# A change to a kernel

A Trainium2 kernel in Tile. Each change is traced through the code before it is run; then its result is given, and at the end why.

## The inputs

From the reference program:

~~~python
kernel_name = 'mk_perceiver_d1_seqx_r2_420c5b'
~~~

The reference program's inputs, by name, type and shape:

~~~text
x: float32 [8, 64, 512]
ctx_1024: float32 [8, 1601, 512]
L0_xattn_Wq: float32 [512, 512]
L0_xattn_Wk: float32 [512, 512]
L0_xattn_Wv: float32 [512, 512]
L0_xattn_gru_wih: float32 [1536, 512]
L0_xattn_gru_whh: float32 [1536, 512]
L0_xattn_gru_bih: float32 [1536]
L0_xattn_gru_bhh: float32 [1536]
L0_xattn_slot_norm_w: float32 [512]
L0_xattn_input_norm_w: float32 [512]
L0_attn_Wqkv: float32 [1536, 512]
L0_attn_bqkv: float32 [1536]
L0_attn_Wo: float32 [512, 512]
L0_attn_bo: float32 [512]
L0_ffn_router_w: float32 [512, 8]
L0_ffn_router_b: float32 [8]
L0_ffn_routed_w1: float32 [8, 512, 256]
L0_ffn_routed_w3: float32 [8, 512, 256]
L0_ffn_routed_w2: float32 [8, 256, 512]
L0_ffn_shared_w1: float32 [2, 512, 256]
L0_ffn_shared_w3: float32 [2, 512, 256]
L0_ffn_shared_w2: float32 [2, 256, 512]
~~~

## The kernel

This version passes the check below.

~~~python
from contextlib import ExitStack
import concourse.bass as bass
import concourse.tile as tile
from concourse import mybir
from concourse.bass import ts
from concourse.masks import make_identity
from concourse._compat import with_exitstack
F32 = mybir.dt.float32
I32 = mybir.dt.int32
AF = mybir.ActivationFunctionType
ALU = mybir.AluOpType
AX = mybir.AxisListType
P = 128
D = 512
DC = D // P
B, S = 8, 64
NPAIR = B * S // P
M = 1601
MT = 12
TAIL = M - MT * P
NMT = MT + 1
ITERS = 3
HEADS, HD = 16, 32
E, E_SH, HF = 8, 2, 256
RSQRT_SEED = 0x5F3759DF
@with_exitstack
def perceiver_kernel(
    ctx: ExitStack,
    tc: tile.TileContext,
    x, ctxp, wq, wk, wv, wihT, whhT, bih, bhh, snw, inw,
    wqkvT, bqkv, woT, bo,
    rw, rb, w1, w3, w2, sw1, sw3, sw2,
    out,
):
    nc = tc.nc
    const = ctx.enter_context(tc.tile_pool(name="const", bufs=1))
    big = ctx.enter_context(tc.tile_pool(name="big", bufs=19))
    tails = ctx.enter_context(tc.tile_pool(name="tails", bufs=2))
    small = ctx.enter_context(tc.tile_pool(name="small", bufs=3))
    ps = ctx.enter_context(tc.tile_pool(name="ps", bufs=8, space=bass.MemoryType.PSUM))
    phase = ctx.enter_context(ExitStack())
    def phase_pool(name):
        phase.close()
        return phase.enter_context(tc.tile_pool(name=name, bufs=1, reuse_waits="tile"))
    def chunk(name):
        return big.tile([P, 2048], F32, tag="chunk", name=name)
    def chunk3(name, a=DC):
        return chunk(name).rearrange("p (a f) -> p a f", a=a)
    def bank(name):
        return ps.tile([P, 512], F32, tag="bank", name=name)
    copies = [0]
    def evacuate(dst, src):
        copies[0] += 1
        if copies[0] % 2:
            nc.vector.tensor_copy(dst, src)
        else:
            nc.scalar.copy(dst, src)
    def rsqrt(dst, v, n, name):
        nc.vector.tensor_scalar(
            dst.bitcast(I32), v.bitcast(I32), 1, None, ALU.logical_shift_right
        )
        nc.vector.tensor_scalar(
            dst.bitcast(I32), dst.bitcast(I32), -1.0, float(RSQRT_SEED), ALU.mult, ALU.add
        )
        t = small.tile([P, 16], F32, tag="newton", name=f"newton_{name}")[:, :n]
        for _ in range(4):
            nc.vector.tensor_mul(t, dst, dst)
            nc.vector.scalar_tensor_tensor(t, t, -0.5, v, ALU.mult, ALU.mult)
            nc.vector.scalar_tensor_tensor(dst, t, 1.5, dst, ALU.add, ALU.mult)
    ident = const.tile([P, P], F32, name="ident")
    make_identity(nc, ident)
    ones = const.tile([P, 1], F32, name="ones")
    nc.gpsimd.memset(ones, 1.0)
    def transpose4(src, name, rows=P):
        pt = bank(f"tr_{name}").rearrange("p (c m) -> p c m", c=DC)
        for c in range(DC):
            nc.tensor.transpose(pt[:, c, :rows], src[:rows, ts(c, P)], ident[:rows, :rows])
        return pt[:, :, :rows]
    xall = const.tile([P, NPAIR, D], F32, name="xall")
    nc.sync.dma_start(xall, x.rearrange("(t p) d -> p t d", p=P))
    def load_w(src, j, name, eng=None):
        t = chunk3(name)
        (eng or nc.scalar).dma_start(
            t, src[:, ts(j, 512)].rearrange("(c p) f -> p c f", p=P)
        )
        return t
    wq_s, wk_s, wv_s = (load_w(w, 0, n) for w, n in ((wq, "wq"), (wk, "wk"), (wv, "wv")))
    snw_s = const.tile([P, DC], F32, name="snw_s")
    inw_s = const.tile([P, DC], F32, name="inw_s")
    with nc.allow_non_contiguous_dma(reason="two short vectors onto partitions"):
        nc.gpsimd.dma_start(snw_s, snw.rearrange("(c p) -> p c", p=P))
        nc.gpsimd.dma_start(inw_s, inw.rearrange("(c p) -> p c", p=P))
    qscale = const.tile([P, DC], F32, name="qscale")
    nc.vector.tensor_scalar_mul(qscale, inw_s, float(D) ** -0.5)
    b_i = const.tile([P, 3 * D], F32, name="b_i")
    b_hn = const.tile([P, D], F32, name="b_hn")
    nc.gpsimd.dma_start(b_i, bih.partition_broadcast(P))
    nc.gpsimd.dma_start(b_hn, bhh[2 * D :].partition_broadcast(P))
    b_h = chunk("b_h")[:, : 2 * D]
    nc.gpsimd.dma_start(b_h, bhh[: 2 * D].partition_broadcast(P))
    nc.vector.tensor_add(b_i[:, : 2 * D], b_i[:, : 2 * D], b_h)
    def matmul4(dst, lhsT, rhs, start=True, stop=True):
        for c in range(DC):
            nc.tensor.matmul(
                dst, lhsT=lhsT(c), rhs=rhs(c),
                start=start and c == 0, stop=stop and c == DC - 1,
            )
    wqk = chunk3("wqk")
    for dc in range(DC):
        pw = bank(f"pwqk_{dc}")
        matmul4(pw, lambda c: wq_s[:, c, ts(dc, P)], lambda c: wk_s[:, c, :])
        nc.vector.tensor_scalar_mul(wqk[:, dc, :], pw, snw_s[:, dc : dc + 1])
    wvi = []
    for j in range(3):
        wih_s = load_w(wihT, j, f"wih_{j}")
        t = chunk3(f"wvi_{j}")
        for dc in range(DC):
            pw = bank(f"pwvi_{j}_{dc}")
            matmul4(pw, lambda c: wv_s[:, c, ts(dc, P)], lambda c: wih_s[:, c, :])
            nc.vector.tensor_scalar_mul(t[:, dc, :], pw, inw_s[:, dc : dc + 1])
        wvi.append(t)
    whh_s = [load_w(whhT, j, f"whh_{j}") for j in range(3)]
    def layernorm(src, name, n=1):
        mv = small.tile([P, NPAIR, 2], F32, tag="mv", name=f"mv_{name}")
        for i in range(n):
            st = small.tile([P, 6], F32, tag="bnst", name=f"bnst_{name}_{i}")
            nc.vector.bn_stats(st, src[:, i, :])
            nc.vector.bn_aggr(mv[:, i, :], st)
        v = small.tile([P, NPAIR], F32, tag="lnv", name=f"lnv_{name}")[:, :n]
        r = small.tile([P, NPAIR], F32, tag="lnr", name=f"lnr_{name}")[:, :n]
        nc.vector.tensor_scalar_add(v, mv[:, :n, 1], 1e-5)
        rsqrt(r, v, n, f"ln_{name}")
        return mv, r
    def normalised(dst, src, mv, r, i):
        nc.vector.tensor_scalar(
            dst, src, mv[:, i, 0:1], r[:, i : i + 1], ALU.subtract, ALU.mult
        )
    mv0, r0 = layernorm(xall, "in", NPAIR)
    work = phase_pool("slot_work")
    for t in range(NPAIR):
        pn, pnT = [], []
        for j in range(2):
            b = 2 * t + j
            rows = ctxp[b, : MT * P, :].rearrange("(p i) d -> p i d", i=MT)
            nat = []
            for k in range(3):
                c = chunk3(f"pn_{b}_{k}")
                nc.sync.dma_start(c, rows[:, 4 * k : 4 * k + 4, :])
                nat += [c[:, i, :] for i in range(4)]
            tl = tails.tile([P, D], F32, tag="tail", name=f"pn_{b}_tail")
            nc.gpsimd.memset(tl, 0.0)
            nc.sync.dma_start(tl[:TAIL, :], ctxp[b, MT * P :, :])
            nat.append(tl)
            ss = small.tile([P, NMT], F32, tag="pss", name=f"pss_{b}", bufs=2)
            for i in range(NMT):
                junk = work.tile([P, D], F32, tag="junk", name=f"junk_{b}_{i}")
                nc.scalar.activation(junk, nat[i], AF.Square, accum_out=ss[:, i : i + 1])
            nc.vector.tensor_scalar(ss, ss, 1.0 / D, 1e-6, ALU.mult, ALU.add)
            ri = small.tile([P, NMT], F32, tag="pri", name=f"pri_{b}", bufs=2)
            rsqrt(ri, ss, NMT, f"p_{b}")
            trT = [chunk3(f"pnT_{b}_{k}") for k in range(3)]
            trT.append(
                tails.tile([P, DC, P], F32, tag="tailT", name=f"pnT_{b}_tail")
            )
            tr = []
            for i in range(NMT):
                nc.vector.tensor_scalar_mul(nat[i], nat[i], ri[:, i : i + 1])
                dst = trT[i // 4][:, :, ts(i % 4, P)]
                evacuate(dst, transpose4(nat[i], f"p_{b}_{i}"))
                tr.append(dst)
            pn.append(nat)
            pnT.append(tr)
        slots = work.tile([P, D], F32, tag="slots", name=f"slots_{t}_0", bufs=2)
        normalised(slots, xall[:, t, :], mv0, r0, t)
        for it in range(ITERS):
            n = f"{t}_{it}"
            ss = small.tile([P, 1], F32, tag="sss", name=f"sss_{n}")
            junk = work.tile([P, D], F32, tag="junk", name=f"junk_{n}")
            nc.scalar.activation(junk, slots, AF.Square, accum_out=ss)
            nc.vector.tensor_scalar(ss, ss, 1.0 / D, 1e-6, ALU.mult, ALU.add)
            ri = small.tile([P, 1], F32, tag="sri", name=f"sri_{n}")
            rsqrt(ri, ss, 1, f"s_{n}")
            sn = work.tile([P, D], F32, tag="nat", name=f"sn_{n}", bufs=2)
            nc.vector.tensor_scalar_mul(sn, slots, ri)
            sT = work.tile([P, DC, P], F32, tag="sT", name=f"sT_{n}")
            nc.scalar.copy(sT, transpose4(slots, f"s_{n}"))
            snT = work.tile([P, DC, P], F32, tag="aT", name=f"snT_{n}", bufs=2)
            nc.vector.tensor_copy(snT, transpose4(sn, f"sn_{n}"))
            pq = bank(f"pq_{n}").rearrange("p (c m) -> p c m", c=DC)
            for dc in range(DC):
                matmul4(
                    pq[:, dc, :], lambda c: wqk[:, c, ts(dc, P)], lambda c: snT[:, c, :]
                )
            qT = work.tile([P, DC, P], F32, tag="qT", name=f"qT_{n}")
            nc.vector.tensor_mul(qT, pq, qscale.unsqueeze(2).to_broadcast([P, DC, P]))
            att = []
            for j in range(2):
                e = work.tile([P, NMT, S], F32, tag="wide", name=f"e_{n}_{j}", bufs=2)
                halves = ((0, 8), (8, NMT))
                scs = []
                for lo, hi in halves:
                    sc = bank(f"sc_{n}_{j}_{lo}").rearrange("p (i k) -> p i k", k=S)
                    for i in range(lo, hi):
                        matmul4(
                            sc[:, i - lo, :],
                            lambda c: pnT[j][i][:, c, :],
                            lambda c: qT[:, c, ts(j, S)],
                        )
                    scs.append(sc)
                mx = small.tile([P, NMT], F32, tag="mx", name=f"mx_{n}_{j}")
                for (lo, hi), sc in zip(halves, scs):
                    nc.vector.reduce_max(mx[:, lo:hi], sc[:, : hi - lo, :], axis=AX.X)
                    nc.vector.tensor_sub(
                        e[:, lo:hi, :], sc[:, : hi - lo, :],
                        mx[:, lo:hi].unsqueeze(2).to_broadcast([P, hi - lo, S]),
                    )
                    nc.scalar.activation(e[:, lo:hi, :], e[:, lo:hi, :], AF.Exp)
                sm = small.tile([P, NMT], F32, tag="sm", name=f"sm_{n}_{j}")
                nc.vector.reduce_sum(sm, e, axis=AX.X)
                nc.vector.reciprocal(sm, sm)
                nc.vector.tensor_mul(e, e, sm.unsqueeze(2).to_broadcast([P, NMT, S]))
                att.append(e)
            pr, pz, phn = (bank(f"{g}_{n}") for g in ("pr", "pz", "phn"))
            for j, pg in enumerate((pr, pz, phn)):
                matmul4(
                    pg, lambda c: sT[:, c, :], lambda c: whh_s[j][:, c, :], stop=j == 2
                )
            pu = bank(f"pu_{n}")
            pc = bank(f"pc_{n}")
            for i in range(NMT):
                k = P if i < MT else TAIL
                for j in range(2):
                    h = slice(j * S, (j + 1) * S)
                    nc.tensor.matmul(
                        pu[h, :], lhsT=att[j][:k, i, :], rhs=pn[j][i][:k, :],
                        start=i == 0, stop=i == MT,
                    )
                    nc.tensor.matmul(
                        pc[h, 0:1], lhsT=att[j][:k, i, :], rhs=ones[:k, :],
                        start=i == 0, stop=i == MT,
                    )
            cs = small.tile([P, 1], F32, tag="cs", name=f"cs_{n}")
            nc.vector.tensor_scalar_add(cs, pc[:, 0:1], 1e-6)
            nc.vector.reciprocal(cs, cs)
            upd = work.tile([P, D], F32, tag="nat", name=f"upd_{n}", bufs=2)
            nc.vector.tensor_scalar_mul(upd, pu, cs)
            uT = work.tile([P, DC, P], F32, tag="aT", name=f"uT_{n}", bufs=2)
            nc.vector.tensor_copy(uT, transpose4(upd, f"u_{n}"))
            pxn = bank(f"pxn_{n}")
            for j, pg in enumerate((pr, pz, pxn)):
                matmul4(
                    pg, lambda c: uT[:, c, :], lambda c: wvi[j][:, c, :], start=j == 2
                )
            rz = work.tile([P, 2, D], F32, tag="wide", name=f"rz_{n}", bufs=2)
            nn = work.tile([P, 2, D], F32, tag="wide", name=f"nn_{n}", bufs=2)
            u, v = nn[:, 0, :], nn[:, 1, :]
            nc.vector.tensor_add(u, phn, b_hn)
            nc.vector.tensor_add(rz[:, 0, :], pr, b_i[:, :D])
            nc.scalar.activation(rz[:, 0, :], rz[:, 0, :], AF.Tanh, scale=0.5)
            nc.vector.tensor_add(rz[:, 1, :], pz, b_i[:, D : 2 * D])
            nc.scalar.activation(rz[:, 1, :], rz[:, 1, :], AF.Tanh, scale=0.5)
            nc.vector.tensor_add(v, pxn, b_i[:, 2 * D :])
            nc.vector.scalar_tensor_tensor(u, rz[:, 0, :], 1.0, u, ALU.add, ALU.mult)
            nc.vector.scalar_tensor_tensor(v, u, 0.5, v, ALU.mult, ALU.add)
            nc.scalar.activation(v, v, AF.Tanh)
            nc.vector.tensor_sub(u, slots, v)
            nc.vector.scalar_tensor_tensor(u, rz[:, 1, :], 1.0, u, ALU.add, ALU.mult)
            slots = work.tile([P, D], F32, tag="slots", name=f"slots_{t}_{it + 1}", bufs=2)
            nc.vector.scalar_tensor_tensor(slots, u, 0.5, v, ALU.mult, ALU.add)
        nc.vector.tensor_add(xall[:, t, :], xall[:, t, :], slots)
    wqkv_s = [load_w(wqkvT, j, f"wqkv_{j}", nc.sync) for j in range(3)]
    wo_s = load_w(woT, 0, "wo", nc.sync)
    bqkv_b = chunk("bqkv_b")
    nc.sync.dma_start(bqkv_b[:, : 3 * D], bqkv.partition_broadcast(P))
    bo_b = bqkv_b[:, 3 * D :]
    nc.sync.dma_start(bo_b, bo.partition_broadcast(P))
    rw_s = const.tile([P, DC, E], F32, name="rw_s")
    nc.sync.dma_start(rw_s, rw.rearrange("(c p) e -> p c e", p=P))
    rb_b = const.tile([P, E], F32, name="rb_b")
    nc.sync.dma_start(rb_b, rb.partition_broadcast(P))
    work = phase_pool("attn_work")
    NI = 8
    A = 4
    scale = float(HD) ** -0.5
    mv1, r1 = layernorm(xall, "att", NPAIR)
    for tp in range(NPAIR // 2):
        psc = [
            bank(f"psc_{tp}_{q}").rearrange("p (i t) -> p i t", t=64) for q in range(4)
        ]
        vn = []
        for h in range(2):
            t = 2 * tp + h
            hx = work.tile([P, D], F32, tag="nat", name=f"ha_{t}")
            normalised(hx, xall[:, t, :], mv1, r1, t)
            hT = work.tile([P, DC, P], F32, tag="aT", name=f"haT_{t}")
            evacuate(hT, transpose4(hx, f"ha_{t}"))
            heads = chunk(f"heads_{t}")
            tr = []
            for j in range(3):
                pp = bank(f"pqkv_{t}_{j}")
                matmul4(pp, lambda c: hT[:, c, :], lambda c: wqkv_s[j][:, c, :])
                nat = work.tile([P, D], F32, tag="junk", name=f"qkv_{t}_{j}", bufs=2)
                nc.vector.tensor_add(nat, pp, bqkv_b[:, ts(j, D)])
                blk = work.tile([P, D], F32, tag="blk", name=f"qkvT_{t}_{j}", bufs=2)
                nc.vector.transpose(blk, nat)
                re = heads[:, ts(j, D)].rearrange("p (i g a) -> p i g a", i=NI, a=A)
                nc.gpsimd.tensor_copy(
                    re.rearrange("p i g a -> p g i a"),
                    blk.rearrange("p (g i a) -> p g i a", g=HEADS, a=A),
                )
                tr.append(re.rearrange("p i g a -> p i (g a)"))
            qT, kT, vT = tr
            for i in range(NI):
                for q in range(4):
                    r = slice(q * 32, (q + 1) * 32)
                    nc.tensor.matmul(
                        psc[q][h * 64 : h * 64 + 64, i, :],
                        lhsT=qT[r, i, :], rhs=kT[r, i, :], start=True, stop=True,
                    )
            pv = bank(f"pv_{t}").rearrange("p (i c) -> p i c", i=4)
            for ip in range(4):
                nc.tensor.transpose(
                    pv[:, ip, :],
                    vT[:, 2 * ip : 2 * ip + 2, :].rearrange("p i s -> p (i s)"),
                    ident,
                )
            v = work.tile([P, 4, P], F32, tag="vn", name=f"vn_{t}", bufs=2)
            evacuate(v, pv)
            vn.append(v)
        po = [
            bank(f"po_{tp}_{par}").rearrange("p (h s) -> p h s", h=2) for par in range(2)
        ]
        for q in range(4):
            mx = small.tile([P, NI], F32, tag="amx", name=f"amx_{tp}_{q}")
            nc.vector.reduce_max(mx, psc[q], axis=AX.X)
            e = work.tile([P, NI, 64], F32, tag="ae", name=f"ae_{tp}_{q}", bufs=2)
            nc.vector.tensor_sub(e, psc[q], mx.unsqueeze(2).to_broadcast([P, NI, 64]))
            nc.scalar.activation(e, e, AF.Exp, scale=scale)
            sm = small.tile([P, NI], F32, tag="asm", name=f"asm_{tp}_{q}")
            nc.vector.reduce_sum(sm, e, axis=AX.X)
            nc.vector.reciprocal(sm, sm)
            nc.vector.tensor_mul(e, e, sm.unsqueeze(2).to_broadcast([P, NI, 64]))
            pt = bank(f"pat_{tp}_{q}").rearrange("p (i s) -> p i s", i=4)
            for ip in range(4):
                nc.tensor.transpose(
                    pt[:, ip, :],
                    e[:, 2 * ip : 2 * ip + 2, :].rearrange("p i s -> p (i s)"),
                    ident,
                )
            eT = work.tile([P, 4, P], F32, tag="aeT", name=f"aeT_{tp}_{q}", bufs=2)
            evacuate(eT, pt)
            for ip in range(4):
                for h in range(2):
                    for par in range(2):
                        r = slice(par * 64, par * 64 + 64)
                        nc.tensor.matmul(
                            po[par][q * 32 : q * 32 + 32, h, ts(ip, 64)],
                            lhsT=vn[h][r, ip, ts(q, 32)],
                            rhs=eT[r, ip, ts(h, 64)],
                            start=True, stop=True,
                        )
        for h in range(2):
            t = 2 * tp + h
            oT = work.tile([P, HEADS, 4, 2, A], F32, tag="junk", name=f"oT_{t}", bufs=2)
            for par in range(2):
                nc.vector.tensor_copy(
                    oT[:, :, :, par, :].rearrange("p g i a -> p i g a"),
                    po[par][:, h, :].rearrange("p (i g a) -> p i g a", i=4, a=A),
                )
            on = work.tile([P, D], F32, tag="nat", name=f"on_{t}")
            nc.vector.transpose(on, oT.rearrange("p g i r a -> p (g i r a)"))
            onT = work.tile([P, DC, P], F32, tag="aT", name=f"onT_{t}")
            evacuate(onT, transpose4(on, f"on_{t}"))
            pp = bank(f"pwo_{t}")
            matmul4(pp, lambda c: onT[:, c, :], lambda c: wo_s[:, c, :])
            nc.gpsimd.tensor_add(xall[:, t, :], xall[:, t, :], bo_b)
            nc.vector.tensor_add(xall[:, t, :], pp, xall[:, t, :])
    work = phase_pool("ffn_work")
    NT = NPAIR * P
    hT = chunk3("hT")
    lg = small.tile([P, NPAIR, E], F32, tag="lg", name="lg", bufs=1)
    mv2, r2 = layernorm(xall, "ffn", NPAIR)
    for t in range(NPAIR):
        hx = work.tile([P, D], F32, tag="nat", name=f"hf_{t}")
        normalised(hx, xall[:, t, :], mv2, r2, t)
        evacuate(hT[:, :, ts(t, P)], transpose4(hx, f"hf_{t}"))
        pl = bank(f"pl_{t}")
        matmul4(pl[:, :E], lambda c: hT[:, c, ts(t, P)], lambda c: rw_s[:, c, :])
        nc.vector.tensor_add(lg[:, t, :], pl[:, :E], rb_b)
    def e_tile(name):
        return small.tile([P, NPAIR, E], F32, tag=name, name=name, bufs=1)
    def row(name):
        return small.tile([P, NPAIR], F32, tag=name, name=name, bufs=1)
    def wide(v):
        return v.unsqueeze(2).to_broadcast([P, NPAIR, E])
    rank = e_tile("rank")
    for e in range(E):
        nc.gpsimd.memset(rank[:, :, e : e + 1], float(E - e))
    hot, top = [], []
    left = lg
    for i in range(2):
        m = row(f"top{i}")
        nc.vector.reduce_max(m, left, axis=AX.X)
        o = e_tile(f"hot{i}")
        nc.vector.tensor_tensor(o, left, wide(m), ALU.is_equal)
        nc.vector.tensor_mul(o, o, rank)
        first = row(f"first{i}")
        nc.vector.reduce_max(first, o, axis=AX.X)
        nc.vector.tensor_tensor(o, o, wide(first), ALU.is_equal)
        hot.append(o)
        top.append(m)
        if i == 0:
            left = e_tile("left")
            nc.vector.scalar_tensor_tensor(left, o, -3.0e38, lg, ALU.mult, ALU.add)
    g1, g2 = row("g1"), row("g2")
    nc.vector.tensor_sub(g2, top[1], top[0])
    nc.scalar.activation(g2, g2, AF.Exp)
    nc.vector.tensor_scalar_add(g1, g2, 1.0)
    nc.vector.reciprocal(g1, g1)
    nc.vector.tensor_mul(g2, g2, g1)
    gates = e_tile("gates")
    nc.vector.tensor_mul(gates, hot[0], wide(g1))
    nc.vector.tensor_mul(hot[1], hot[1], wide(g2))
    nc.vector.tensor_add(gates, gates, hot[1])
    HC = HF // P
    experts = [(sw1, sw3, sw2, [0, 1], None)]
    experts += [(w1, w3, w2, [e], e) for e in range(E)]
    for wa, wb, wc, which, gate in experts:
        hidden = []
        for e in which:
            n = f"{'s' if gate is None else 'r'}{e}"
            up = chunk(f"up_{n}").rearrange("p (w c f) -> p w c f", w=2, c=DC)
            nc.sync.dma_start(up[:, 0], wa[e].rearrange("(c p) f -> p c f", p=P))
            nc.sync.dma_start(up[:, 1], wb[e].rearrange("(c p) f -> p c f", p=P))
            dn = chunk(f"dn_{n}")
            down = dn[:, :1024].rearrange("p (c f) -> p c f", c=HC)
            g = dn[:, 1024:].rearrange("p (c f) -> p c f", c=HC)
            nc.sync.dma_start(down, wc[e].rearrange("(c p) f -> p c f", p=P))
            for hc in range(HC):
                pa, pb = bank(f"pa_{n}_{hc}"), bank(f"pb_{n}_{hc}")
                matmul4(pa, lambda c: up[:, 0, c, ts(hc, P)], lambda c: hT[:, c, :])
                matmul4(pb, lambda c: up[:, 1, c, ts(hc, P)], lambda c: hT[:, c, :])
                th = work.tile([P, NT], F32, tag="ae", name=f"th_{n}_{hc}", bufs=2)
                nc.scalar.activation(th, pa, AF.Tanh, scale=0.5)
                nc.vector.scalar_tensor_tensor(th, th, 1.0, pa, ALU.add, ALU.mult)
                nc.vector.scalar_tensor_tensor(
                    g[:, hc, :], th, 0.5, pb, ALU.mult, ALU.mult
                )
                hidden.append((g[:, hc, :], down[:, hc, :]))
        for t in range(NPAIR):
            py = bank(f"py_{n}_{t}")
            for i, (g, down) in enumerate(hidden):
                nc.tensor.matmul(
                    py, lhsT=g[:, ts(t, P)], rhs=down,
                    start=i == 0, stop=i == len(hidden) - 1,
                )
            if gate is None:
                nc.vector.tensor_add(xall[:, t, :], py, xall[:, t, :])
            else:
                nc.vector.scalar_tensor_tensor(
                    xall[:, t, :], py, gates[:, t, gate : gate + 1], xall[:, t, :],
                    ALU.mult, ALU.add,
                )
            if gate == E - 1:
                nc.scalar.dma_start(out[ts(t, P), :], xall[:, t, :])
def kernel(**inputs):
    import numpy as np
    import concourse.bacc as bacc
    from concourse.bass_utils import run_bass_kernel_spmd as run
    given = {k: np.asarray(v) for k, v in inputs.items()}
    xa = {k[len("L0_xattn_"):]: v for k, v in given.items() if k.startswith("L0_xattn_")}
    at = {k[len("L0_attn_"):]: v for k, v in given.items() if k.startswith("L0_attn_")}
    ff = {k[len("L0_ffn_"):]: v for k, v in given.items() if k.startswith("L0_ffn_")}
    def by_kind(w):
        return np.moveaxis(w.reshape(HEADS, 3, HD, -1), 1, 0).reshape(w.shape)
    arrays = {
        "x": given["x"].reshape(B * S, D),
        "ctxp": given["ctx_1024"],
        "wq": xa["Wq"], "wk": xa["Wk"], "wv": xa["Wv"],
        "wihT": xa["gru_wih"].T, "whhT": xa["gru_whh"].T,
        "bih": xa["gru_bih"], "bhh": xa["gru_bhh"],
        "snw": xa["slot_norm_w"], "inw": xa["input_norm_w"],
        "wqkvT": by_kind(at["Wqkv"]).T, "bqkv": by_kind(at["bqkv"]),
        "woT": at["Wo"].T, "bo": at["bo"],
        "rw": ff["router_w"], "rb": ff["router_b"],
        "w1": ff["routed_w1"], "w3": ff["routed_w3"], "w2": ff["routed_w2"],
        "sw1": ff["shared_w1"], "sw3": ff["shared_w3"], "sw2": ff["shared_w2"],
    }
    arrays = {k: np.ascontiguousarray(v) for k, v in arrays.items()}
    nc = bacc.Bacc("TRN2", target_bir_lowering=False, num_devices=1)
    args = [
        nc.dram_tensor(f"in_{k}", v.shape, mybir.dt.from_np(v.dtype), kind="ExternalInput").ap()
        for k, v in arrays.items()
    ]
    out = nc.dram_tensor("out", (B * S, D), F32, kind="ExternalOutput").ap()
    with tile.TileContext(nc) as tc:
        perceiver_kernel(tc, *args, out)
    r = run(nc, [{f"in_{k}": v for k, v in arrays.items()}], core_ids=[0])
    return np.asarray(r.results[0]["out"]).reshape(B, S, D)
~~~

## The check

Each version is built for the chip and then run in the instruction-level simulator with its race detector on. The run must end, and the outputs must be finite and agree with the reference within bounds. A version can fail by a data race, a semaphore race, a deadlock, NaN or inf, wrong values, a read of memory that it has not written, or a refusal by the build. The simulator fills memory that was never written with NaN and refuses most reads of bytes that still belong to an earlier tile. Tile gives a tile its slot at its first write; tiles of one tag take their slots in the order in which the code first writes them, while other ready work may be reordered; a deadlock over slots is found when the kernel is built.

## Change 1, to the kernel above

~~~diff
--- before.py
+++ after.py
@@ -23,6 +23,9 @@
 HEADS, HD = 16, 32
 E, E_SH, HF = 8, 2, 256
 RSQRT_SEED = 0x5F3759DF
+GROUPS = ((0, 384), (384, 768), (768, 1152), (1152, M))
+GW = max(hi - lo for lo, hi in GROUPS)
+NATW = D + 1
 @with_exitstack
 def perceiver_kernel(
     ctx: ExitStack,
@@ -34,20 +37,24 @@
 ):
     nc = tc.nc
     const = ctx.enter_context(tc.tile_pool(name="const", bufs=1))
-    big = ctx.enter_context(tc.tile_pool(name="big", bufs=19))
-    tails = ctx.enter_context(tc.tile_pool(name="tails", bufs=2))
+    big = ctx.enter_context(tc.tile_pool(name="big", bufs=1))
     small = ctx.enter_context(tc.tile_pool(name="small", bufs=3))
-    ps = ctx.enter_context(tc.tile_pool(name="ps", bufs=8, space=bass.MemoryType.PSUM))
+    ps = ctx.enter_context(tc.tile_pool(name="ps", bufs=4, space=bass.MemoryType.PSUM))
+    dram = ctx.enter_context(
+        tc.tile_pool(name="dram", bufs=1, space=bass.MemoryType.DRAM)
+    )
     phase = ctx.enter_context(ExitStack())
     def phase_pool(name):
         phase.close()
         return phase.enter_context(tc.tile_pool(name=name, bufs=1, reuse_waits="tile"))
-    def chunk(name):
-        return big.tile([P, 2048], F32, tag="chunk", name=name)
-    def chunk3(name, a=DC):
-        return chunk(name).rearrange("p (a f) -> p a f", a=a)
-    def bank(name):
-        return ps.tile([P, 512], F32, tag="bank", name=name)
+    SLOTS = {"w": (7, 2048), "nat": (6, 4 * NATW), "ctxT": (4, DC * GW)}
+    def chunk(name, tag="w"):
+        bufs, width = SLOTS[tag]
+        return big.tile([P, width], F32, tag=tag, name=name, bufs=bufs)
+    def chunk3(name, tag="w", a=DC):
+        return chunk(name, tag)[:, :2048].rearrange("p (a f) -> p a f", a=a)
+    def bank(name, tag="ring"):
+        return ps.tile([P, 512], F32, tag=tag, name=name)
     copies = [0]
     def evacuate(dst, src):
         copies[0] += 1
@@ -62,29 +69,32 @@
         nc.vector.tensor_scalar(
             dst.bitcast(I32), dst.bitcast(I32), -1.0, float(RSQRT_SEED), ALU.mult, ALU.add
         )
-        t = small.tile([P, 16], F32, tag="newton", name=f"newton_{name}")[:, :n]
+        t = small.tile([P, 2 * NMT], F32, tag="newton", name=f"newton_{name}")[:, :n]
         for _ in range(4):
             nc.vector.tensor_mul(t, dst, dst)
             nc.vector.scalar_tensor_tensor(t, t, -0.5, v, ALU.mult, ALU.mult)
             nc.vector.scalar_tensor_tensor(dst, t, 1.5, dst, ALU.add, ALU.mult)
     ident = const.tile([P, P], F32, name="ident")
     make_identity(nc, ident)
-    ones = const.tile([P, 1], F32, name="ones")
-    nc.gpsimd.memset(ones, 1.0)
-    def transpose4(src, name, rows=P):
-        pt = bank(f"tr_{name}").rearrange("p (c m) -> p c m", c=DC)
+    def transpose4(src, name, rows=P, tag="ring"):
+        pt = bank(f"tr_{name}", tag).rearrange("p (c m) -> p c m", c=DC)
         for c in range(DC):
             nc.tensor.transpose(pt[:, c, :rows], src[:rows, ts(c, P)], ident[:rows, :rows])
         return pt[:, :, :rows]
     xall = const.tile([P, NPAIR, D], F32, name="xall")
-    nc.sync.dma_start(xall, x.rearrange("(t p) d -> p t d", p=P))
-    def load_w(src, j, name, eng=None):
-        t = chunk3(name)
-        (eng or nc.scalar).dma_start(
-            t, src[:, ts(j, 512)].rearrange("(c p) f -> p c f", p=P)
-        )
+    def queue(dst, src):
+        tc.keep_in_program_order(nc.sync.dma_start(dst, src))
+    def load_w(src, j, name, eng=None, dst=None):
+        t = chunk3(name) if dst is None else dst
+        issue = eng if eng is queue else eng.dma_start
+        issue(t, src[:, ts(j, 512)].rearrange("(c p) f -> p c f", p=P))
         return t
-    wq_s, wk_s, wv_s = (load_w(w, 0, n) for w, n in ((wq, "wq"), (wk, "wk"), (wv, "wv")))
+    setup = phase_pool("setup")
+    def temp_w(name):
+        return setup.tile([P, DC, D], F32, tag=name, name=name)
+    wq_s = load_w(wq, 0, "wq", nc.scalar, chunk3("wq", "nat"))
+    wk_s = load_w(wk, 0, "wk", nc.sync, chunk3("wk", "nat"))
+    wv_s = load_w(wv, 0, "wv", nc.scalar, temp_w("wv"))
     snw_s = const.tile([P, DC], F32, name="snw_s")
     inw_s = const.tile([P, DC], F32, name="inw_s")
     with nc.allow_non_contiguous_dma(reason="two short vectors onto partitions"):
@@ -92,13 +102,6 @@
         nc.gpsimd.dma_start(inw_s, inw.rearrange("(c p) -> p c", p=P))
     qscale = const.tile([P, DC], F32, name="qscale")
     nc.vector.tensor_scalar_mul(qscale, inw_s, float(D) ** -0.5)
-    b_i = const.tile([P, 3 * D], F32, name="b_i")
-    b_hn = const.tile([P, D], F32, name="b_hn")
-    nc.gpsimd.dma_start(b_i, bih.partition_broadcast(P))
-    nc.gpsimd.dma_start(b_hn, bhh[2 * D :].partition_broadcast(P))
-    b_h = chunk("b_h")[:, : 2 * D]
-    nc.gpsimd.dma_start(b_h, bhh[: 2 * D].partition_broadcast(P))
-    nc.vector.tensor_add(b_i[:, : 2 * D], b_i[:, : 2 * D], b_h)
     def matmul4(dst, lhsT, rhs, start=True, stop=True):
         for c in range(DC):
             nc.tensor.matmul(
@@ -107,19 +110,19 @@
             )
     wqk = chunk3("wqk")
     for dc in range(DC):
-        pw = bank(f"pwqk_{dc}")
+        pw = bank(f"pwqk_{dc}", ("ring", "gate")[dc % 2])
         matmul4(pw, lambda c: wq_s[:, c, ts(dc, P)], lambda c: wk_s[:, c, :])
         nc.vector.tensor_scalar_mul(wqk[:, dc, :], pw, snw_s[:, dc : dc + 1])
     wvi = []
     for j in range(3):
-        wih_s = load_w(wihT, j, f"wih_{j}")
+        wih_s = load_w(wihT, j, f"wih_{j}", (nc.sync, nc.scalar)[j % 2], temp_w(f"wih_{j}"))
         t = chunk3(f"wvi_{j}")
         for dc in range(DC):
-            pw = bank(f"pwvi_{j}_{dc}")
+            pw = bank(f"pwvi_{j}_{dc}", ("ring", "gate")[dc % 2])
             matmul4(pw, lambda c: wv_s[:, c, ts(dc, P)], lambda c: wih_s[:, c, :])
             nc.vector.tensor_scalar_mul(t[:, dc, :], pw, inw_s[:, dc : dc + 1])
         wvi.append(t)
-    whh_s = [load_w(whhT, j, f"whh_{j}") for j in range(3)]
+    nc.sync.dma_start(xall, x.rearrange("(t p) d -> p t d", p=P))
     def layernorm(src, name, n=1):
         mv = small.tile([P, NPAIR, 2], F32, tag="mv", name=f"mv_{name}")
         for i in range(n):
@@ -136,148 +139,229 @@
             dst, src, mv[:, i, 0:1], r[:, i : i + 1], ALU.subtract, ALU.mult
         )
     mv0, r0 = layernorm(xall, "in", NPAIR)
-    work = phase_pool("slot_work")
-    for t in range(NPAIR):
-        pn, pnT = [], []
+    kept = [
+        [
+            dram.tile([P, DC * (hi - lo)], F32, name=f"kept_{b}_{g}")
+            for g, (lo, hi) in enumerate(GROUPS)
+        ]
+        for b in range(B)
+    ]
+    rms_of, inv_of = {}, {}
+    def load_rows(t, name):
+        rows = []
+        for j in range(2):
+            rows.append([])
+        for k in range(3):
+            for j in range(2):
+                b = 2 * t + j
+                c = chunk(f"pn_{b}_{k}_{name}", "nat").rearrange("p (a f) -> p a f", a=4)
+                src = ctxp[b, : MT * P, :].rearrange("(p i) d -> p i d", i=MT)
+                queue(c[:, :, :D], src[:, 4 * k : 4 * k + 4, :])
+                rows[j] += [(c, i) for i in range(4)]
         for j in range(2):
             b = 2 * t + j
-            rows = ctxp[b, : MT * P, :].rearrange("(p i) d -> p i d", i=MT)
-            nat = []
+            tl = big.tile([P, 1, NATW], F32, tag="tail", name=f"tail_{b}_{name}", bufs=2)
+            queue(tl[:TAIL, 0, :D], ctxp[b, MT * P :, :])
+            rows[j].append((tl, 0))
+        return rows
+    def set_rms(t, rows):
+        for j in range(2):
             for k in range(3):
-                c = chunk3(f"pn_{b}_{k}")
-                nc.sync.dma_start(c, rows[:, 4 * k : 4 * k + 4, :])
-                nat += [c[:, i, :] for i in range(4)]
-            tl = tails.tile([P, D], F32, tag="tail", name=f"pn_{b}_tail")
-            nc.gpsimd.memset(tl, 0.0)
-            nc.sync.dma_start(tl[:TAIL, :], ctxp[b, MT * P :, :])
-            nat.append(tl)
-            ss = small.tile([P, NMT], F32, tag="pss", name=f"pss_{b}", bufs=2)
-            for i in range(NMT):
-                junk = work.tile([P, D], F32, tag="junk", name=f"junk_{b}_{i}")
-                nc.scalar.activation(junk, nat[i], AF.Square, accum_out=ss[:, i : i + 1])
-            nc.vector.tensor_scalar(ss, ss, 1.0 / D, 1e-6, ALU.mult, ALU.add)
-            ri = small.tile([P, NMT], F32, tag="pri", name=f"pri_{b}", bufs=2)
-            rsqrt(ri, ss, NMT, f"p_{b}")
-            trT = [chunk3(f"pnT_{b}_{k}") for k in range(3)]
-            trT.append(
-                tails.tile([P, DC, P], F32, tag="tailT", name=f"pnT_{b}_tail")
+                nc.gpsimd.tensor_copy(
+                    rows[j][4 * k][0][:, :, D], rms_of[t][:, 4 * k : 4 * k + 4, j]
+                )
+            nc.gpsimd.tensor_copy(
+                rows[j][MT][0][:TAIL, :, D], rms_of[t][:TAIL, MT : MT + 1, j]
             )
-            tr = []
-            for i in range(NMT):
-                nc.vector.tensor_scalar_mul(nat[i], nat[i], ri[:, i : i + 1])
-                dst = trT[i // 4][:, :, ts(i % 4, P)]
-                evacuate(dst, transpose4(nat[i], f"p_{b}_{i}"))
-                tr.append(dst)
-            pn.append(nat)
-            pnT.append(tr)
-        slots = work.tile([P, D], F32, tag="slots", name=f"slots_{t}_0", bufs=2)
-        normalised(slots, xall[:, t, :], mv0, r0, t)
-        for it in range(ITERS):
-            n = f"{t}_{it}"
-            ss = small.tile([P, 1], F32, tag="sss", name=f"sss_{n}")
-            junk = work.tile([P, D], F32, tag="junk", name=f"junk_{n}")
-            nc.scalar.activation(junk, slots, AF.Square, accum_out=ss)
-            nc.vector.tensor_scalar(ss, ss, 1.0 / D, 1e-6, ALU.mult, ALU.add)
-            ri = small.tile([P, 1], F32, tag="sri", name=f"sri_{n}")
-            rsqrt(ri, ss, 1, f"s_{n}")
-            sn = work.tile([P, D], F32, tag="nat", name=f"sn_{n}", bufs=2)
-            nc.vector.tensor_scalar_mul(sn, slots, ri)
-            sT = work.tile([P, DC, P], F32, tag="sT", name=f"sT_{n}")
-            nc.scalar.copy(sT, transpose4(slots, f"s_{n}"))
-            snT = work.tile([P, DC, P], F32, tag="aT", name=f"snT_{n}", bufs=2)
-            nc.vector.tensor_copy(snT, transpose4(sn, f"sn_{n}"))
-            pq = bank(f"pq_{n}").rearrange("p (c m) -> p c m", c=DC)
-            for dc in range(DC):
-                matmul4(
-                    pq[:, dc, :], lambda c: wqk[:, c, ts(dc, P)], lambda c: snT[:, c, :]
-                )
-            qT = work.tile([P, DC, P], F32, tag="qT", name=f"qT_{n}")
-            nc.vector.tensor_mul(qT, pq, qscale.unsqueeze(2).to_broadcast([P, DC, P]))
-            att = []
+    def prepare(t):
+        rows = load_rows(t, "a")
+        ss = small.tile([P, NMT, 2], F32, tag="pss", name=f"pss_{t}", bufs=2)
+        nc.gpsimd.memset(ss, 0.0)
+        cols = []
+        for j in range(2):
+            cols.append([None] * len(GROUPS))
+        for g, (lo, hi) in enumerate(GROUPS):
             for j in range(2):
-                e = work.tile([P, NMT, S], F32, tag="wide", name=f"e_{n}_{j}", bufs=2)
-                halves = ((0, 8), (8, NMT))
-                scs = []
-                for lo, hi in halves:
-                    sc = bank(f"sc_{n}_{j}_{lo}").rearrange("p (i k) -> p i k", k=S)
-                    for i in range(lo, hi):
-                        matmul4(
-                            sc[:, i - lo, :],
-                            lambda c: pnT[j][i][:, c, :],
-                            lambda c: qT[:, c, ts(j, S)],
-                        )
-                    scs.append(sc)
-                mx = small.tile([P, NMT], F32, tag="mx", name=f"mx_{n}_{j}")
-                for (lo, hi), sc in zip(halves, scs):
-                    nc.vector.reduce_max(mx[:, lo:hi], sc[:, : hi - lo, :], axis=AX.X)
-                    nc.vector.tensor_sub(
-                        e[:, lo:hi, :], sc[:, : hi - lo, :],
-                        mx[:, lo:hi].unsqueeze(2).to_broadcast([P, hi - lo, S]),
+                b = 2 * t + j
+                ct = chunk(f"pT_{b}_{g}_a", "ctxT")[:, : DC * (hi - lo)]
+                c3 = ct.rearrange("p (c m) -> p c m", c=DC)
+                for i in range(lo // P, (hi + P - 1) // P):
+                    k = P if i < MT else TAIL
+                    src = rows[j][i][0][:k, rows[j][i][1], :D]
+                    junk = work.tile([P, D], F32, tag="junk", name=f"junk_{b}_{i}")
+                    nc.scalar.activation(
+                        junk[:k], src, AF.Square, accum_out=ss[:k, i, j : j + 1]
                     )
-                    nc.scalar.activation(e[:, lo:hi, :], e[:, lo:hi, :], AF.Exp)
-                sm = small.tile([P, NMT], F32, tag="sm", name=f"sm_{n}_{j}")
-                nc.vector.reduce_sum(sm, e, axis=AX.X)
-                nc.vector.reciprocal(sm, sm)
-                nc.vector.tensor_mul(e, e, sm.unsqueeze(2).to_broadcast([P, NMT, S]))
-                att.append(e)
-            pr, pz, phn = (bank(f"{g}_{n}") for g in ("pr", "pz", "phn"))
-            for j, pg in enumerate((pr, pz, phn)):
-                matmul4(
-                    pg, lambda c: sT[:, c, :], lambda c: whh_s[j][:, c, :], stop=j == 2
-                )
-            pu = bank(f"pu_{n}")
-            pc = bank(f"pc_{n}")
-            for i in range(NMT):
-                k = P if i < MT else TAIL
+                    evacuate(
+                        c3[:, :, i * P - lo : i * P - lo + k],
+                        transpose4(src, f"p_{b}_{i}", k, "gate"),
+                    )
+                queue(kept[b][g], ct)
+                cols[j][g] = c3
+        v = small.tile([P, NMT, 2], F32, tag="pv", name=f"pv_{t}", bufs=2)
+        nc.vector.tensor_scalar(v, ss, 1.0 / D, 1e-6, ALU.mult, ALU.add)
+        ri = const.tile([P, NMT, 2], F32, name=f"inv_{t}")
+        flat = "p i j -> p (i j)"
+        rsqrt(ri.rearrange(flat), v.rearrange(flat), 2 * NMT, f"p_{t}")
+        rms = const.tile([P, NMT, 2], F32, name=f"rms_{t}")
+        nc.vector.tensor_mul(rms, v, ri)
+        inv_of[t], rms_of[t] = ri, rms
+        return rows, cols
+    def load_columns(t, name):
+        cols = [[], []]
+        for g, (lo, hi) in enumerate(GROUPS):
+            for j in range(2):
+                ct = chunk(f"pT_{2 * t + j}_{g}_{name}", "ctxT")[:, : DC * (hi - lo)]
+                queue(ct, kept[2 * t + j][g])
+                cols[j].append(ct.rearrange("p (c m) -> p c m", c=DC))
+        return cols
+    whh_s = [load_w(whhT, j, f"whh_{j}", nc.scalar) for j in range(3)]
+    b_i = const.tile([P, 3 * D], F32, name="b_i")
+    b_hn = const.tile([P, D], F32, name="b_hn")
+    nc.gpsimd.dma_start(b_i, bih.partition_broadcast(P))
+    nc.gpsimd.dma_start(b_hn, bhh[2 * D :].partition_broadcast(P))
+    b_h = setup.tile([P, 2 * D], F32, tag="b_h", name="b_h")
+    nc.gpsimd.dma_start(b_h, bhh[: 2 * D].partition_broadcast(P))
+    nc.vector.tensor_add(b_i[:, : 2 * D], b_i[:, : 2 * D], b_h)
+    work = phase_pool("slot_work")
+    slots_of, sT_of = {}, {}
+    def attend(t, it, cols):
+        n = f"{t}_{it}"
+        slots = slots_of[t]
+        sT = work.tile([P, DC, P], F32, tag="sT", name=f"sT_{n}", bufs=2)
+        nc.vector.tensor_copy(sT, transpose4(slots, f"s_{n}"))
+        sT_of[t] = sT
+        ss = small.tile([P, 1], F32, tag="sss", name=f"sss_{n}")
+        junk = work.tile([P, D], F32, tag="junk", name=f"junk_{n}")
+        nc.scalar.activation(junk, slots, AF.Square, accum_out=ss)
+        nc.vector.tensor_scalar(ss, ss, 1.0 / D, 1e-6, ALU.mult, ALU.add)
+        ri = small.tile([P, 1], F32, tag="sri", name=f"sri_{n}")
+        pq = bank(f"pq_{n}")
+        matmul4(pq, lambda c: sT[:, c, :], lambda c: wqk[:, c, :])
+        q = work.tile([P, D], F32, tag="nat", name=f"q_{n}", bufs=2)
+        nc.scalar.copy(q, pq)
+        rsqrt(ri, ss, 1, f"s_{n}")
+        qT = work.tile([P, DC, P], F32, tag="qT", name=f"qT_{n}")
+        nc.vector.tensor_mul(
+            qT, transpose4(q, f"q_{n}"), qscale.unsqueeze(2).to_broadcast([P, DC, P])
+        )
+        raw = work.tile([P, NMT * P], F32, tag="wide", name=f"raw_{n}", bufs=3)
+        nc.gpsimd.memset(raw[:, M:], 0.0)
+        for g, (lo, hi) in enumerate(GROUPS):
+            sc = bank(f"sc_{n}_{g}")[:, : hi - lo]
+            for c in range(DC):
                 for j in range(2):
-                    h = slice(j * S, (j + 1) * S)
                     nc.tensor.matmul(
-                        pu[h, :], lhsT=att[j][:k, i, :], rhs=pn[j][i][:k, :],
+                        sc[j * S : (j + 1) * S, :],
+                        lhsT=qT[:, c, ts(j, S)], rhs=cols[j][g][:, c, :],
+                        start=c == 0, stop=c == DC - 1,
+                    )
+            nc.scalar.mul(raw[:, lo:hi], sc, ri)
+        e = work.tile([P, NMT * P], F32, tag="wide", name=f"e_{n}", bufs=3)
+        mx = small.tile([P, 2 * NMT], F32, tag="mx", name=f"mx_{n}")
+        sm = small.tile([P, 2 * NMT], F32, tag="sm", name=f"sm_{n}")
+        inv = inv_of[t].rearrange("p i j -> p (i j)")
+        for lo in range(0, NMT, 4):
+            hi = min(lo + 4, NMT)
+            pt = bank(f"tr_e_{n}_{lo}")[:, : (hi - lo) * P]
+            for i in range(lo, hi):
+                nc.tensor.transpose(pt[:, ts(i - lo, P)], raw[:, ts(i, P)], ident)
+            r, w = slice(2 * lo, 2 * hi), 2 * (hi - lo)
+            def rows3(v):
+                return v.rearrange("p (r k) -> p r k", k=S)
+            def wide(v):
+                return v[:, r].unsqueeze(2).to_broadcast([P, w, S])
+            ee = rows3(e[:, lo * P : hi * P])
+            nc.vector.reduce_max(mx[:, r], rows3(pt), axis=AX.X)
+            nc.vector.tensor_sub(ee, rows3(pt), wide(mx))
+            nc.vector.tensor_mul(ee, ee, wide(inv))
+            nc.scalar.activation(ee, ee, AF.Exp)
+            nc.vector.reduce_sum(sm[:, r], ee, axis=AX.X)
+            nc.vector.reciprocal(sm[:, r], sm[:, r])
+            nc.vector.tensor_mul(sm[:, r], sm[:, r], inv[:, r])
+            nc.vector.tensor_mul(ee, ee, wide(sm))
+        return e.rearrange("p (i k) -> p i k", k=P)
+    def update(t, it, e, rows):
+        n = f"{t}_{it}"
+        slots, sT = slots_of[t], sT_of[t]
+        set_rms(t, rows)
+        H = D // 2
+        pa, pb = bank(f"pu_{n}_a"), bank(f"pu_{n}_b")
+        for i in range(NMT):
+            k = P if i < MT else TAIL
+            for dst, cs in ((pa[:, :H], slice(0, H)), (pb[:, : H + 1], slice(H, NATW))):
+                for j in range(2):
+                    c, a = rows[j][i]
+                    nc.tensor.matmul(
+                        dst[j * S : (j + 1) * S, :],
+                        lhsT=e[:k, i, ts(j, S)], rhs=c[:k, a, cs],
                         start=i == 0, stop=i == MT,
                     )
-                    nc.tensor.matmul(
-                        pc[h, 0:1], lhsT=att[j][:k, i, :], rhs=ones[:k, :],
-                        start=i == 0, stop=i == MT,
-                    )
-            cs = small.tile([P, 1], F32, tag="cs", name=f"cs_{n}")
-            nc.vector.tensor_scalar_add(cs, pc[:, 0:1], 1e-6)
-            nc.vector.reciprocal(cs, cs)
-            upd = work.tile([P, D], F32, tag="nat", name=f"upd_{n}", bufs=2)
-            nc.vector.tensor_scalar_mul(upd, pu, cs)
-            uT = work.tile([P, DC, P], F32, tag="aT", name=f"uT_{n}", bufs=2)
-            nc.vector.tensor_copy(uT, transpose4(upd, f"u_{n}"))
-            pxn = bank(f"pxn_{n}")
-            for j, pg in enumerate((pr, pz, pxn)):
-                matmul4(
-                    pg, lambda c: uT[:, c, :], lambda c: wvi[j][:, c, :], start=j == 2
-                )
-            rz = work.tile([P, 2, D], F32, tag="wide", name=f"rz_{n}", bufs=2)
-            nn = work.tile([P, 2, D], F32, tag="wide", name=f"nn_{n}", bufs=2)
-            u, v = nn[:, 0, :], nn[:, 1, :]
-            nc.vector.tensor_add(u, phn, b_hn)
-            nc.vector.tensor_add(rz[:, 0, :], pr, b_i[:, :D])
-            nc.scalar.activation(rz[:, 0, :], rz[:, 0, :], AF.Tanh, scale=0.5)
-            nc.vector.tensor_add(rz[:, 1, :], pz, b_i[:, D : 2 * D])
-            nc.scalar.activation(rz[:, 1, :], rz[:, 1, :], AF.Tanh, scale=0.5)
-            nc.vector.tensor_add(v, pxn, b_i[:, 2 * D :])
-            nc.vector.scalar_tensor_tensor(u, rz[:, 0, :], 1.0, u, ALU.add, ALU.mult)
-            nc.vector.scalar_tensor_tensor(v, u, 0.5, v, ALU.mult, ALU.add)
-            nc.scalar.activation(v, v, AF.Tanh)
-            nc.vector.tensor_sub(u, slots, v)
-            nc.vector.scalar_tensor_tensor(u, rz[:, 1, :], 1.0, u, ALU.add, ALU.mult)
-            slots = work.tile([P, D], F32, tag="slots", name=f"slots_{t}_{it + 1}", bufs=2)
-            nc.vector.scalar_tensor_tensor(slots, u, 0.5, v, ALU.mult, ALU.add)
-        nc.vector.tensor_add(xall[:, t, :], xall[:, t, :], slots)
-    wqkv_s = [load_w(wqkvT, j, f"wqkv_{j}", nc.sync) for j in range(3)]
-    wo_s = load_w(woT, 0, "wo", nc.sync)
+        pr, pz, phn, pxn = (bank(f"{g}_{n}", "gate") for g in ("pr", "pz", "phn", "pxn"))
+        for j, pg in enumerate((pr, pz, phn)):
+            matmul4(
+                pg, lambda c: sT[:, c, :], lambda c: whh_s[j][:, c, :], stop=j == 2
+            )
+        cs = small.tile([P, 1], F32, tag="cs", name=f"cs_{n}")
+        nc.vector.tensor_scalar_add(cs, pb[:, H : H + 1], 1e-6)
+        nc.vector.reciprocal(cs, cs)
+        upd = work.tile([P, D], F32, tag="nat", name=f"upd_{n}", bufs=2)
+        nc.vector.tensor_scalar_mul(upd[:, :H], pa[:, :H], cs)
+        nc.scalar.mul(upd[:, H:], pb[:, :H], cs)
+        uT = work.tile([P, DC, P], F32, tag="uT", name=f"uT_{n}")
+        nc.vector.tensor_copy(uT, transpose4(upd, f"u_{n}"))
+        for j, pg in enumerate((pr, pz, pxn)):
+            matmul4(
+                pg, lambda c: uT[:, c, :], lambda c: wvi[j][:, c, :], start=j == 2
+            )
+        r, z, u, v = (
+            work.tile([P, D], F32, tag=f"gate_{g}", name=f"{g}_{n}") for g in "rzuv"
+        )
+        nc.vector.tensor_add(u, phn, b_hn)
+        nc.vector.tensor_add(r, pr, b_i[:, :D])
+        nc.scalar.activation(r, r, AF.Tanh, scale=0.5)
+        nc.vector.tensor_add(z, pz, b_i[:, D : 2 * D])
+        nc.scalar.activation(z, z, AF.Tanh, scale=0.5)
+        nc.vector.tensor_add(v, pxn, b_i[:, 2 * D :])
+        nc.vector.scalar_tensor_tensor(u, r, 1.0, u, ALU.add, ALU.mult)
+        nc.vector.scalar_tensor_tensor(v, u, 0.5, v, ALU.mult, ALU.add)
+        nc.scalar.activation(v, v, AF.Tanh)
+        nc.vector.tensor_sub(u, slots, v)
+        nc.vector.scalar_tensor_tensor(u, z, 1.0, u, ALU.add, ALU.mult)
+        new = work.tile([P, D], F32, tag="slots", name=f"slots_{t}_{it + 1}", bufs=4)
+        nc.vector.scalar_tensor_tensor(new, u, 0.5, v, ALU.mult, ALU.add)
+        slots_of[t] = new
+        if it == ITERS - 1:
+            nc.gpsimd.tensor_add(xall[:, t, :], xall[:, t, :], new)
+    for pair in range(0, NPAIR, 2):
+        both = (pair, pair + 1)
+        for t in both:
+            slots_of[t] = work.tile([P, D], F32, tag="slots", name=f"slots_{t}_0", bufs=4)
+            normalised(slots_of[t], xall[:, t, :], mv0, r0, t)
+        for it in range(ITERS):
+            att, rows = {}, {}
+            for t in both:
+                if it == 0:
+                    rows[t], cols = prepare(t)
+                else:
+                    cols = load_columns(t, str(it))
+                att[t] = attend(t, it, cols)
+            for t in both:
+                if it:
+                    rows[t] = load_rows(t, str(it))
+                update(t, it, att[t], rows[t])
+    wqkv_s = [
+        load_w(wqkvT, j, f"wqkv_{j}", queue, chunk3(f"wqkv_{j}", "nat")) for j in range(3)
+    ]
+    wo_s = load_w(woT, 0, "wo", queue, chunk3("wo", "nat"))
     bqkv_b = chunk("bqkv_b")
-    nc.sync.dma_start(bqkv_b[:, : 3 * D], bqkv.partition_broadcast(P))
+    queue(bqkv_b[:, : 3 * D], bqkv.partition_broadcast(P))
     bo_b = bqkv_b[:, 3 * D :]
-    nc.sync.dma_start(bo_b, bo.partition_broadcast(P))
+    queue(bo_b, bo.partition_broadcast(P))
     rw_s = const.tile([P, DC, E], F32, name="rw_s")
-    nc.sync.dma_start(rw_s, rw.rearrange("(c p) e -> p c e", p=P))
+    queue(rw_s, rw.rearrange("(c p) e -> p c e", p=P))
     rb_b = const.tile([P, E], F32, name="rb_b")
-    nc.sync.dma_start(rb_b, rb.partition_broadcast(P))
+    queue(rb_b, rb.partition_broadcast(P))
     work = phase_pool("attn_work")
     NI = 8
     A = 4
@@ -285,7 +369,7 @@
     mv1, r1 = layernorm(xall, "att", NPAIR)
     for tp in range(NPAIR // 2):
         psc = [
-            bank(f"psc_{tp}_{q}").rearrange("p (i t) -> p i t", t=64) for q in range(4)
+            bank(f"psc_{tp}_{q}", "gate").rearrange("p (i t) -> p i t", t=64) for q in range(4)
         ]
         vn = []
         for h in range(2):
@@ -429,15 +513,17 @@
         hidden = []
         for e in which:
             n = f"{'s' if gate is None else 'r'}{e}"
-            up = chunk(f"up_{n}").rearrange("p (w c f) -> p w c f", w=2, c=DC)
-            nc.sync.dma_start(up[:, 0], wa[e].rearrange("(c p) f -> p c f", p=P))
-            nc.sync.dma_start(up[:, 1], wb[e].rearrange("(c p) f -> p c f", p=P))
+            up = chunk(f"up_{n}", "nat")[:, :2048].rearrange(
+                "p (w c f) -> p w c f", w=2, c=DC
+            )
+            queue(up[:, 0], wa[e].rearrange("(c p) f -> p c f", p=P))
+            queue(up[:, 1], wb[e].rearrange("(c p) f -> p c f", p=P))
             dn = chunk(f"dn_{n}")
             down = dn[:, :1024].rearrange("p (c f) -> p c f", c=HC)
             g = dn[:, 1024:].rearrange("p (c f) -> p c f", c=HC)
-            nc.sync.dma_start(down, wc[e].rearrange("(c p) f -> p c f", p=P))
+            queue(down, wc[e].rearrange("(c p) f -> p c f", p=P))
             for hc in range(HC):
-                pa, pb = bank(f"pa_{n}_{hc}"), bank(f"pb_{n}_{hc}")
+                pa, pb = bank(f"pa_{n}_{hc}"), bank(f"pb_{n}_{hc}", "gate")
                 matmul4(pa, lambda c: up[:, 0, c, ts(hc, P)], lambda c: hT[:, c, :])
                 matmul4(pb, lambda c: up[:, 1, c, ts(hc, P)], lambda c: hT[:, c, :])
                 th = work.tile([P, NT], F32, tag="ae", name=f"th_{n}_{hc}", bufs=2)
@@ -448,7 +534,7 @@
                 )
                 hidden.append((g[:, hc, :], down[:, hc, :]))
         for t in range(NPAIR):
-            py = bank(f"py_{n}_{t}")
+            py = bank(f"py_{n}_{t}", ("ring", "gate")[t % 2])
             for i, (g, down) in enumerate(hidden):
                 nc.tensor.matmul(
                     py, lhsT=g[:, ts(t, P)], rhs=down,
~~~

### Trace

**Step 1, the hunks in order.**
- Constants: `GROUPS` has widths 384, 384, 384 and 449, so `GW` = 449. `NATW` = 513.
- Pools: `big` is split into tags `w` (7), `nat` (6), `ctxT` (4) and `tail` (2). PSUM becomes `ring` and `gate`, 4 banks each. A DRAM pool is new.
- `rsqrt` gets a 26-wide scratch tile. `ones` is gone. `transpose4` takes a bank tag. `queue` keeps sync DMAs in program order.
- Setup weights move into a `setup` pool, with wq and wk in `nat`. The `xall` load and the GRU biases move later.
- `prepare`, `load_rows`, `set_rms`, `load_columns`, `attend` and `update` replace the inline loop. Two values of t run interleaved.
- Later phases: wqkv, wo and `up` go to `nat`, loads go through `queue`, and some banks go to `gate`.

**Step 2, space.** The sum is near the limit, so it is taken in bytes per partition, each tile padded to 32.
- `const`: 512 + 8192 + 96 + 6144 + 2048 + 8·128 (inv, rms) + 128 + 32 = 18176.
- `big`: 7·8192 + 6·8224 + 4·7200 + 2·2080 = 57344 + 49344 + 28800 + 4160 = 139648.
- `small`: newton, mx and sm at 384 each, pss and pv at 256 each, eight tags of one padded line times three buffers (mv, bnst, lnv, lnr, sss, sri, cs, amx) plus asm at 96 each, then the single-buffer routing tiles at 960. That is 1152 + 512 + 864 + 960 = 3488.
- `slot_work`: slots 8192, junk 2048, sT 4096, nat 4096, qT 2048, wide 3·6656 = 19968, uT 2048, gates 8192, in all 50688.

The total is 212000. The Trainium skill's SBUF page gives 224 KiB less 16 KiB of descriptor scratch, about 208 KiB. It fits by about 800 bytes, unless a helper takes hidden scratch. PSUM is 2·4 = 8 banks, exactly full.

**Step 3, the setup moves.** Who writes the biases before their first read? `nc.gpsimd.dma_start(b_i, ...)` and the `tensor_add` with `b_h` precede `phase_pool("slot_work")`, and `update` reads them later. `layernorm(xall, "in", NPAIR)` follows the `xall` load. The `w` tag takes wqk, three wvi and three whh, which is seven tiles for seven slots. `bqkv_b` is the eighth and waits for one of these to retire. That needs only the slot phase to end.

**Step 4, unwritten bytes.** The tail tile is written on 65 rows only (`TAIL` = 1601 − 1536). Its reads use `[:k` with k = 65. `ss` is zeroed first, so rows 65 to 127 of its last entry give v = 1e-6, which is finite. `raw[:, M:]` is zeroed over columns 1601 to 1663 before the transposes. Column 512 of each row tile is filled by `set_rms` before the second-half matmul reads `slice(H, NATW)`. All reads here have a writer.

**Step 5, operands.** `sc` is at most 449 fp32, or 1796 bytes, within one bank. The two halves j write partitions 0–63 and 64–127, which are different quadrants, so their accumulation groups do not clear each other's bits. `pb[:, : H + 1]` is 257 columns. GpSimd touches only SBUF operands in `set_rms` and in the final `xall` add. These are legal.

**Step 6, `ctxT` inside one `prepare`.** There are eight column tiles for four slots. Can group 2 be written? It needs group 0 released, and the readers of group 0 are its store to `kept` and, later in the code, `sc_{n}_0` in `attend`. That matmul needs qT, which comes from slots through ring banks `tr_s`, `pq` and `tr_q`, none of them gate banks. The scaling by `ri` uses the `newton` tag after `p_t`, and `p_t` needs only the Square passes over loaded rows. Those passes read `src`, not the `ctxT` tiles. With reordering, t = 0 proceeds: group 0 scored, group 2 evacuated, and on to group 3. No cycle here.

**Step 7, `nat` across the pair at it = 0.** The driver runs `for t in both:` with `rows[t], cols = prepare(t)` and `att[t] = attend(t, it, cols)`. Only after that loop does a second loop call `update(t, it, att[t], rows[t])`.

Trip t = 0: `load_rows(0, "a")` writes chunks for k = 0..2 and j = 0..1. That is six `nat` tiles, plus two `tail` tiles. wq and wk retire after wqk, so all six slots go to t = 0. Their last readers are the `pu` matmuls of `update(0, 0)`, `rhs=c[:k, a, cs]`.

Trip t = 1: `load_rows(1, "a")` needs six more `nat` slots and two more `tail` slots. None is free. The first load waits for `update(0, 0)`.

Can the scheduler bring `update(0, 0)` forward, since its data depend on nothing of t = 1? Its first PSUM tiles are `pa, pb = bank(f"pu_{n}_a"), bank(f"pu_{n}_b")`, in tag `ring`. First writes in a tag keep code order. Ahead of them in `ring` stand all banks of `attend(1, 0)`: `tr_s_1_0`, `pq_1_0`, `tr_q_1_0`, `sc_1_0_0` to `sc_1_0_3`, and `tr_e_1_0_*`.

`sc_1_0_0` is first written by a matmul whose moving operand is `cols[j][g]`. Those columns are evacuated from transposes of `rows[j][i]` of t = 1, the rows not yet loaded.

**Step 8, closing the loop.** The rows of t = 1 wait for `nat` slots. The slots wait for the `pu_0_0` matmuls. `pu_0_0` waits for its turn in `ring` behind `sc_1_0_0`. `sc_1_0_0` waits for the columns of t = 1, and so for the rows of t = 1. The cycle does not depend on timing.

Is there a second way out? The gate banks give none: `tr_p_2_0` and the rest of `prepare(1)` precede `pr_0_0` in `gate`. The `tail` tag, two slots, gives the same cycle on its own. Nothing in `prepare` releases rows early, because `return rows, cols` hands them to `update`.

**Step 9, the later trips.** At it = 1, rows are loaded inside the update loop, directly before each `update`, so six slots suffice there. `load_columns` reads `kept`, written at it = 0. In the expert phase `up` retires after its matmuls, while `dn` rotates with `hT` held, which leaves room. The trouble is confined to it = 0 of each pair.

**Step 10, weighing.** The slot cycle at pair 0, it = 0 is certain on every schedule that keeps first-write order per tag, and it is met while the kernel is built. A space refusal is the only rival, with about 800 bytes to spare by the count above. The forecast is a deadlock over the `nat` and `tail` slots against the `ring` order.

Verdict before the run: it deadlocks (chance of passing: 4 in 100).

### Result

The version deadlocked.

~~~text
DeadlockException: Deadlock detected!
Tile pss_3_2882 (needed by I-2883, InstMemset from kernel.py::179) is waiting for a slot of tag 'pss' of pool 'small' (bufs=2); all of that tag's slots are held by pss_1_694, pss_2_2485.
Tile pn_2_0_a_678 (needed by I-679, InstDMACopy from kernel.py::86) is waiting for a slot of tag 'nat' of pool 'big' (bufs=6); all of that tag's slots are held by pn_0_0_a_281, pn_0_1_a_285, pn_0_2_a_289, pn_1_0_a_283, pn_1_1_a_287, pn_1_2_a_291.
If the tiles on a line above must be live at the same time, raise bufs= for their tag or give some of them another tag.
  line 582, in kernel: with tile.TileContext(nc) as tc:
~~~

## Trying a fix

Steps 7 and 8 found this fault. The message's pn_2_0_a_678 is the first row tile of t = 1, and the six holders of nat, pn_0_0_a_281 to pn_1_2_a_291, are the rows that t = 0 keeps for update(0, 0). The pss line follows from it.

~~~diff
--- before.py
+++ after.py
@@ -207,5 +207,5 @@
         nc.vector.tensor_mul(rms, v, ri)
         inv_of[t], rms_of[t] = ri, rms
-        return rows, cols
+        return cols
     def load_columns(t, name):
         cols = [[], []]
@@ -343,11 +343,10 @@
             for t in both:
                 if it == 0:
-                    rows[t], cols = prepare(t)
+                    cols = prepare(t)
                 else:
                     cols = load_columns(t, str(it))
                 att[t] = attend(t, it, cols)
             for t in both:
-                if it:
-                    rows[t] = load_rows(t, str(it))
+                rows[t] = load_rows(t, str(it))
                 update(t, it, att[t], rows[t])
     wqkv_s = [
~~~

The rows of prepare now end at their Square and transposes, so nat and tail free up before t = 1 loads. Each update loads its own rows, and set_rms fills column D in those new tiles. The names stay distinct, a against 0, and no space is added. The new loads stand in the sync order behind the kept stores of both t, which need only the attend matmuls. The roughly 800 spare bytes and a hidden race remain as risks. Chance of passing: 79 in 100.

The patched version passed the check.

The run confirms that the patch, with its two hunks together, removes the deadlock; the patched version was not run on a chip. It cures the fault. It gives up holding the first rows up to their `update`: `ctxp` is read once more at it = 0. Calling `update` right after `attend` at it = 0 is another place, untried, and costs that trip's interleaving. The forecast's "need only the attend matmuls" is false: the kept stores also need the loaded rows, their transposes and evacuations.

## Why change 1 failed

The deciding rule is in the stated check, that tiles of one tag are first written in code order; besides, a slot frees only after the last use of its tile. Where a tag has no free slot for its next tile, the held tiles close a cycle if the last reader of each of them stands, in the order of another tag, behind work that needs that next tile.

The kernel before the change also held its rows up to the `pu` matmuls. But it finished each t before it loaded the next, and its 19 chunk slots covered seven weight tiles and the twelve row and column tiles of one t.

On a chip. The build stops while the instructions are being ordered, so no program exists and nothing reaches a chip.

The trace in hindsight. Steps 7 and 8 decided it, and they hold: the message bears out the slot holders and the waiting tile, while the `ring` edge is read from the code. The space sum of step 2 recounts to 212000, and neither run reports a space refusal. The `tail` cycle of step 8 is likely by the same arithmetic, but the message does not name it; in the patched version `prepare` no longer hands its rows on, so that hold is gone too. The trace did not foresee the `pss` line. The memset of `pss_2` likely ran ahead while `pss_1` waited for rows never loaded, and the patched version passes with `bufs=2` there, so that line needed no cure of its own. The later trips of step 9 ran in the patched version, which passed.

To carry over. When a change interleaves two iterations, count the slots each holds until its last reader, and check whether that reader's output tag, first written in code order, stands behind work that needs those same slots.
